# A change to a kernel

A Trainium2 kernel in raw Bass. Each change is traced through the code before it is run; then its result is given, and at the end why.

## The kernel

This version passes the check below. Parts that the changes do not touch are left out, as marked.

~~~python
import concourse.bass as bass
from concourse import mybir
from contextlib import ExitStack
F32 = mybir.dt.float32
F32R = mybir.dt.float32r
ALU = mybir.AluOpType
ACT = mybir.ActivationFunctionType
AX = mybir.AxisListType
P = 128
KIB = 1024
def gnn_lstm_kernel(nc, x, adj, W1, b1, g1, be1, W2, b2, g2, be2,
                    Wg0, bg0, Wg1, bg1, Wih, Whh, bih, bhh, out):
    B, N, D = x.shape
    TT = N // P
    HH = W1.shape[0] // P
    GB = 4
    NG = B // GB
    GC = GB * N
    BANK = 512
    CHUNKS = NG // 2
    CB = 2 * GB
    SKIP = Wih.shape[0]
    GATES = Wih.shape[1] // P
    RG = TT * GB
    EPS = 1e-5
    R_B1, R_G1, R_BE1 = 0, HH, 2 * HH
# ... lines 27 to 29 left out
    R_BG = R_BHH + SKIP * GATES
    ROWS = R_BG + 2
    ctx = ExitStack()
    with ctx:
# ... lines 34 to 41 left out
        NMAT = 2 * SKIP - 1
# ... lines 43 to 46 left out
        z1 = at("z1", [P, HH, NG, GC], F32, AT_Z)
        h_hi = at("h_hi", [P, CHUNKS, CB * N], F32R, AT_Z)
        h_lo = at("h_lo", [P, CHUNKS, CB * N], F32R, AT_Z + 32 * KIB)
        z2 = at("z2", [P, NG, GC], F32, AT_Z2)
        agg_hi = at("agg_hi", [P, 2, GC], F32R, AT_Z2)
        agg_lo = at("agg_lo", [P, 2, GC], F32R, AT_Z2 + 8 * KIB)
# ... lines 53 to 55 left out
        raw_2 = at("raw_2", [P, HH * P], F32, AT_Z2 + 28 * KIB)
        raw_g = at("raw_g", [P, 2, D], F32, AT_Z2 + 29 * KIB)
        raw_v = at("raw_v", [ROWS, D], F32, AT_Z2 + 31 * KIB)
        normed2 = at("normed2", [P, 2, TT, GB, D], F32, AT_Z2)
        w1_hi = at("w1_hi", [P, HH, P], F32R, AT_Z2 + 22 * KIB)
        w1_lo = at("w1_lo", [P, HH, P], F32R, AT_Z2 + 23 * KIB)
        adj_t = at("adj_t", [P, TT, N], F32, AT_Z2 + 24 * KIB)
        mid_hi = at("mid_hi", [P, CHUNKS, BANK], F32R, AT_Z2)
        mid_lo = at("mid_lo", [P, CHUNKS, BANK], F32R, AT_Z2 + 8 * KIB)
        cell = at("cell", [P, CHUNKS, BANK], F32, AT_Z2 + 16 * KIB)
# ... lines 66 to 68 left out
        wl_hi = at("wl_hi", [P, NMAT, GATES, P], F32R, AT_WL)
        wl_lo = at("wl_lo", [P, NMAT, GATES, P], F32R, AT_WL + NMAT * 2 * KIB)
        normed = at("normed", [P, 2, TT, GB, D], F32, AT_Y)
        y_col = at("y_col", [P, 2, GC], F32, AT_Y)
        s_hi = at("s_hi", [P, 2, GC], F32R, AT_S)
        s_lo = at("s_lo", [P, 2, GC], F32R, AT_S + 8 * KIB)
        r_hi = at("r_hi", [P, 2, GC], F32R, AT_R)
        r_lo = at("r_lo", [P, 2, GC], F32R, AT_R + 8 * KIB)
        gate = at("gate", [P, SLOTS, GATES, BANK], F32, AT_Y)
        st1 = at("st1", [P, HH, 2 * NG, 6], F32, AT_R + 15 * KIB)
        st2 = at("st2", [P, 2 * NG, 6], F32, AT_Y)
        w2_t = at("w2_t", [P, HH, P], F32, AT_R + 14 * KIB)
        raw_a = at("raw_a", [P, TT, N], F32, AT_Z + 48 * KIB)
        a_norm = at("a_norm", [P, TT, N], F32, AT_Z + 50 * KIB)
        raw_1 = at("raw_1", [P, HH, D], F32, AT_Z + 52 * KIB)
        ahat_t = at("ahat_t", [P, TT, N], F32, AT_Z + 54 * KIB)
        lnst1 = at("lnst1", [P, CHUNKS, 2 * RG, 6], F32, AT_Z + 60 * KIB)
        lnt1 = at("lnt1", [P, CHUNKS, 6, 2 * RG], F32, AT_Z + 62 * KIB)
        w1_t = at("w1_t", [P, HH, P], F32, AT_Z + 56 * KIB)
        s_t = at("s_t", [P, 2, GC], F32, AT_S)
        agg_t = at("agg_t", [P, 2, GC], F32, AT_Z2)
        raw_l = at("raw_l", [P, NMAT, GATES, D], F32, AT_R)
# ... lines 91 to 95 left out
        ident = sb("ident", [P, P])
# ... lines 97 to 102 left out
        vec = sb("vec", [P, ROWS])
        lbias = sb("lbias", [P, SKIP * GATES])
        mv = sb("mv", [P, 3, 2])
        sc_a = sb("sc_a", [P, 3])
        sh_a = sb("sh_a", [P, 3])
        deg = sb("deg", [P, 5, TT])
        bnt = sb("bnt", [P, 4, HH])
# ... lines 110 to 113 left out
        rstd1 = sb("rstd1", [P, CHUNKS, 2 * RG])
        shift1 = sb("shift1", [P, CHUNKS, 2 * RG])
        rstd = sb("rstd", [P, 2, RG])
        shift = sb("shift", [P, 2, RG])
        ps = ctx.enter_context(nc.psum_tensor("ps", [P, 8, BANK], F32))
        def both(first):
            return ps[:, first:first + 2, :].rearrange("p a c -> p (a c)")
        def sem(name):
            return ctx.enter_context(nc.semaphore(name))
        ld_adj, ld_w1, ld_w, ld_vec, ld_lstm = (sem(n) for n in ("ld_adj", "ld_w1", "ld_w", "ld_vec", "ld_lstm"))
        EARLY = 3
        LOADS = [(0, GB // 2), (GB // 2, GB // 2), (GB, GB)] + [(c * CB, CB) for c in range(1, CHUNKS)]
        ld_x = [sem(f"ld_x{n}") for n in range(len(LOADS))]
        BATCHES = [(g * GB, GB) for g in range(EARLY, 4)] + [(c * CB, CB) for c in range(2, CHUNKS)]
        FIRST_STATS = 2 * EARLY + len(BATCHES)
        FIRST_TILES = NG + EARLY
        FIRST_TAILS = NG - EARLY
        const_ready = sem("const_ready")
        adj_ps, adj_sb = sem("adj_ps"), sem("adj_sb")
        sums_ps = sem("sums_ps")
# ... lines 134 to 139 stand in the diff
        rs_ps = sem("rs_ps")
        rs_read = sem("rs_read")
        whole_bank = sem("whole_bank")
        seeded_1, seeded_2 = sem("seeded_1"), sem("seeded_2")
        ident_ready = sem("ident_ready")
        wl_ps, wl_head, wl_done = sem("wl_ps"), sem("wl_head"), sem("wl_done")
        step = sem("step")
        pstep = sem("pstep")
        var_ready, root_ready = sem("var_ready"), sem("root_ready")
        st_ready, stat_ready = sem("st_ready"), sem("stat_ready")
# ... lines 150 to 155 stand in the diff
        y_ready, y_ps, x1_ready = sem("y_ready"), sem("y_ps"), sem("x1_ready")
        n_ready, n_head, n_tail = sem("n_ready"), sem("n_head"), sem("n_tail")
        agg2_ps, agg2_head, agg2_tail = (sem(n) for n in ("agg2_ps", "agg2_head", "agg2_tail"))
        r_ps, r_head, r_tail = sem("r_ps"), sem("r_head"), sem("r_tail")
        u_ps, u_head, u_tail = sem("u_ps"), sem("u_head"), sem("u_tail")
        h_ps, h_head, h_tail = sem("h_ps"), sem("h_head"), sem("h_tail")
        gates_ps = sem("gates_ps")
        gates_sb = sem("gates_sb")
        c_ready, tc_ready, h_done = sem("c_ready"), sem("tc_ready"), sem("h_done")
        even_ready, odd_ready = sem("even_ready"), sem("odd_ready")
        out_ps, row_ready = sem("out_ps"), sem("row_ready")
        out_done = sem("out_done")
        ACT_TILES = RG // 4
        HB = GB // 2
        def half_rows(v, h):
            return v.rearrange("p (t b) -> p t b", b=GB)[:, :, h * HB:(h + 1) * HB]
        def half_tiles(v, h):
            return v[:, :, h * HB:(h + 1) * HB, :]
        def batch_rows(first, graphs):
            return slice(first % CB // GB * RG, (first % CB + graphs) // GB * RG)
        def half_of_group(v, h):
            return half_tiles(v.rearrange("p (t b d) -> p t b d", t=TT, b=GB), h)
        STEPS = []
        for w in range(1, SKIP + 1):
            windows = N // w
            parts = -(-windows * CB // BANK)
            for part in range(parts):
                first, end = (-(-windows * k // parts) for k in (part, part + 1))
                for s in range(w):
                    STEPS.append((w, s, first, end - first))
# ... lines 186 to 209 left out
        final_unit = (CHUNKS - 1, LAST)
        UNIT, PIECE, ROW_BANK = {}, {}, {}
# ... lines 212 to 232 left out
        def gate_half_at(f, half):
            return GATE_AT[UNIT[final_unit], f] + half * GATES
        def columns(half):
            return slice(half * (BANK // 2), (half + 1) * (BANK // 2))
# ... lines 237 to 240 left out
        def cell_of(c, n):
            w, s, first, count = STEPS[n]
            if w == 1:
                return gate[:, UNIT[c, n] % SLOTS, 0, 0:count * CB]
            return cell[:, c, 0:count * CB]
# ... lines 246 to 256 left out
        def _(sp):
            def load_x(n):
                first, graphs = LOADS[n]
                sp.dma_start(x_row[:, first:first + graphs, :, :],
                             x[first:first + graphs, :, :].rearrange("b (p t) d -> p b t d", t=TT)).then_inc(ld_x[n], 16)
# ... lines 262 to 270 left out
            for w in range(SKIP):
                sp.dma_start(raw_l[:, w, :, :], Wih[w].rearrange("(q p) d -> p q d", p=P)).then_inc(ld_lstm, 16)
            for w in range(1, SKIP):
                sp.dma_start(raw_l[:, SKIP + w - 1, :, :], Whh[w].rearrange("(q p) d -> p q d", p=P)).then_inc(ld_lstm, 16)
            for row, v in ((R_B1, b1), (R_G1, g1), (R_BE1, be1)):
                sp.dma_start(raw_v[row:row + HH, :], v.rearrange("(k p) -> k p", p=P)).then_inc(ld_vec, 16)
            for row, v in ((R_B2, b2), (R_G2, g2), (R_BE2, be2)):
                sp.dma_start(raw_v[row:row + 1, :], v.rearrange("(k p) -> k p", p=P)).then_inc(ld_vec, 16)
            for row, v in ((R_BG, bg0), (R_BG + 1, bg1)):
                sp.dma_start(raw_v[row:row + 1, :], v.rearrange("(k p) -> k p", p=P)).then_inc(ld_vec, 16)
            for row, v in ((R_BIH, bih), (R_BHH, bhh)):
                sp.dma_start(raw_v[row:row + SKIP * GATES, :], v.rearrange("w (q p) -> (w q) p", p=P)).then_inc(ld_vec, 16)
# ... lines 283 to 289 left out
        def _(pool):
            pool.memset(ident[:, :], 0.0).then_inc(const_ready, 1)
# ... lines 292 to 297 left out
            links = {"value": 0}
            def link(instruction):
                links["value"] = links["value"] + 1
                instruction.then_inc(pstep, 1)
                pool.wait_ge(pstep, links["value"])
# ... lines 303 to 333 left out
            for g in range(EARLY):
                c, k = divmod(g, 2)
                rows = slice(k * RG, (k + 1) * RG)
                for h in range(2):
# ... lines 338 to 341 left out
                    link(pool.tensor_tensor(root_, v, minus_half, ALU.pow))
# ... lines 343 to 351 left out
            for n, (first, graphs) in enumerate(BATCHES):
                c, rows = first // CB, batch_rows(first, graphs)
                half_r, v4, less_mean2 = (lnt1[:, c, t, rows] for t in (2, 4, 5))
                pool.wait_ge(st_ready, 2 * EARLY + n + 1)
                link(pool.tensor_tensor(half_r, v4, powers[:, 0:v4.shape[-1]], ALU.pow))
                pool.tensor_tensor(shift1[:, c, rows], less_mean2, half_r, ALU.mult)
                pool.tensor_scalar(rstd1[:, c, rows], half_r, 2.0, None, ALU.mult).then_inc(stat_ready, 1)
                pool.wait_ge(stat_ready, 2 * EARLY + n + 1)
                for g in range(first // GB, (first + graphs) // GB):
                    rows = slice(g % 2 * RG, (g % 2 + 1) * RG)
                    normalise(normed, EARLY + g, g, rstd1[:, c, rows], shift1[:, c, rows], max(0, g - 2 - EARLY + 1))
            root(1, bnt[:, 1, 0:HH], bnt[:, 0, 0:HH])
            root(2, bnt[:, 1, 0:1], bnt[:, 0, 0:1])
            for h in range(2):
# ... lines 366 to 368 left out
                link(pool.tensor_tensor(root_, v, minus_half, ALU.pow))
# ... lines 370 to 376 left out
            for g in range(1, NG):
# ... lines 378 to 381 left out
        def _(pe):
# ... lines 383 to 386 left out
            def aggregate(k, a_hi, a_lo, done, graphs=range(GB)):
                for b in graphs:
                    for m in range(TT):
                        rows = slice((m * GB + b) * D, (m * GB + b + 1) * D)
# ... lines 391 to 393 left out
            def early_aggregate(g):
                k = g % 2
                for h in range(2):
# ... lines 397 to 399 left out
                    for b in range(h * HB, (h + 1) * HB):
                        for m in range(TT):
                            rows = slice((m * GB + b) * D, (m * GB + b + 1) * D)
# ... lines 403 to 405 left out
            def early_product(g):
                for c in range(2):
                    cols = slice(c * BANK, (c + 1) * BANK)
                    pe.wait_ge(early_sb, 2 * g + c + 1)
                    for hh in range(HH):
                        if g:
                            pe.wait_ge(z1_sb, 2 * (g - 1) + hh + 1)
                        last = pe.matmul(ps[:, 4 + 2 * hh + c, :], w1_t[:, hh, :], agg_t[:, g % 2, cols],
                                         start=True, stop=True)
                        if c:
                            last.then_inc(z1_ps, 1)
            def weights_1(g, hh, c):
                cols = slice(c * BANK, (c + 1) * BANK)
                return three(ps[:, 4 + 2 * hh + c, :], w1_hi[:, hh, :], w1_lo[:, hh, :],
                             agg_hi[:, g % 2, cols], agg_lo[:, g % 2, cols], True, True)
            def aggregate_1(g):
                pe.wait_ge(n_tail, g - EARLY + 1)
                if g - 2 < EARLY:
                    pe.wait_ge(early_sb, 2 * (g - 2) + 2)
                else:
                    pe.wait_ge(agg_tail, g - 2 - EARLY + 1)
                aggregate(g % 2, ahat_hi, ahat_lo, agg_ps)
            def first_product(g):
                pe.wait_ge(agg_tail, g - EARLY + 1)
                for hh in range(HH):
                    pe.wait_ge(z1_sb, 2 * (g - 1) + hh + 1)
# ... lines 432 to 437 stand in the diff
                for n in range(TT):
                    last = pe.matmul(ps[:, 7, t:t + 1], raw_a[:, n, t:N:TT], ones[:, 0:1], start=n == 0, stop=n == TT - 1)
            last.then_inc(sums_ps, 1)
            for m in range(TT):
                for n in range(TT):
                    last = pe.transpose(ps[:, 0, m * N + n * P:m * N + (n + 1) * P],
                                        raw_a[:, n, m:N:TT], ident[:, :])
            last.then_inc(adj_ps, 1)
            pe.wait_ge(scaled, 1)
            for m in range(TT):
                for n in range(TT):
                    last = pe.transpose(ps[:, 4 + m, n * P:(n + 1) * P],
                                        a_norm[:, n, m:N:TT], ident[:, :])
                last.then_inc(ahat_ps, 1)
            pe.wait_ge(ld_w1, 16)
            for k in range(HH):
                last = pe.transpose(ps[:, 6, k * P:(k + 1) * P], raw_1[:, k, :], ident[:, :])
            last.then_inc(w1_ps, 1)
            pe.wait_ge(ahat_whole, TT)
            pe.wait_ge(adj_sb, 1)
            early_aggregate(0)
            pe.wait_ge(w1_whole, 1)
            for g in range(1, EARLY):
                early_product(g - 1)
                early_aggregate(g)
            pe.wait_ge(ahat_ready, 1)
            pe.wait_ge(w1_ready, 1)
            aggregate_1(EARLY)
            early_product(EARLY - 1)
# ... lines 467 to 476 stand in the diff
            last.then_inc(w2_ps, 1)
# ... lines 478 to 507 stand in the diff
                                     start=hh == 0, stop=hh == HH - 1, skip_group_check=True)
                last.then_inc(z2_ps, 1)
            pe.wait_ge(wl_done, 4)
            transpose_lstm(4, NMAT - 4)
            def rows_again(k, bank):
                for t in range(TT):
                    for b in range(GB):
                        last = pe.transpose(ps[:, bank + t, b * D:(b + 1) * D],
                                            y_col[:, k, b * N + t:(b + 1) * N:TT], ident[:, :])
                last.then_inc(y_ps, 1)
            for h in range(2):
                pe.wait_ge(y_ready, h + 1)
                for t in range(TT):
                    for b in range(HB):
                        first = (h * HB + b) * N + t
                        last = pe.transpose(ps[:, 4 + h, (t * HB + b) * D:(t * HB + b + 1) * D],
                                            y_col[:, 0, first:first + N - t:TT], ident[:, :])
                last.then_inc(y_ps, 1)
            pe.wait_ge(y_ready, 3)
            pe.wait_ge(z2_sb, 2 + NG)
# ... lines 528 to 531 left out
            pe.wait_ge(wl_done, NMAT)
# ... lines 533 to 547 left out
            def first_weights(i, k):
                pe.wait_ge(seeded_1, 2 * i + k + 1)
                for c in range(2):
                    pe.wait_ge(agg2_tail, 2 * (2 * i + k) + c + 1)
                    dst = ps[:, 4 + 2 * k + c, :]
                    cols = slice(c * BANK, (c + 1) * BANK)
                    three(dst, wg_hi[:, 0, :], wg_lo[:, 0, :], s_hi[:, k, cols], s_lo[:, k, cols],
                          False, True).then_inc(r_ps, 1)
            def second_weights(i, k, rows_too):
                if rows_too:
                    pe.wait_ge(x1_ready, 2 * i + 5 + k + 1)
                for n in range(GB * TT):
                    if n % 4 == 0:
                        pe.wait_ge(r_tail, 2 * (2 * i + k) + n // 4 + 1)
                    cols = slice(n // TT * N + n % TT, (n // TT + 1) * N, TT)
                    dst = ps[:, 2 * k + n // 4, (n % 4) * P:(n % 4 + 1) * P]
                    pe.matmul(dst, r_hi[:, k, cols], wg_hi[:, 1, :], start=True, stop=False, skip_group_check=True)
                    pe.matmul(dst, r_hi[:, k, cols], wg_lo[:, 1, :], start=False, stop=False, skip_group_check=True)
                    last = pe.matmul(dst, r_lo[:, k, cols], wg_hi[:, 1, :], start=False, stop=True, skip_group_check=True)
                    if n % 4 == 3:
                        last.then_inc(u_ps, 1)
            def second_aggregate(i, k):
                pe.wait_ge(seeded_2, 2 * i + k + 1)
                for b in range(GB):
                    if b % 2 == 0:
                        pe.wait_ge(u_tail, 2 * (2 * i + k) + b // 2 + 1)
                    for m in range(TT):
                        cols = slice(b * N + m * P, b * N + (m + 1) * P)
                        last = three(ps[:, 4 + 2 * k + b // 2, (b % 2) * N:(b % 2 + 1) * N],
                                     s_hi[:, k, cols], s_lo[:, k, cols],
# ... lines 578 to 615 left out
            def last_unit():
                c, n = final_unit
                w, s, first, count = STEPS[n]
# ... lines 619 to 633 left out
            def unit(c, n, within):
                w, s, first, count = STEPS[n]
                u = UNIT[c, n]
                cols = count * CB
                x_hi, x_lo = (seq(t, c, w, s, first, count) for t in (h_hi, h_lo))
                if w == 1:
                    pe.wait_ge(h_tail, 2 + (2 * c + 2 if u < 2 else NG))
                    if u == 1:
                        pe.wait_ge(h_tail, 2 + NG - 1)
# ... lines 643 to 692 left out
        def _(act):
            def normalise(dst, n, i, k, rstd_, shift_, tiles):
                for m in range(RG - tiles, RG):
                    t, b = divmod(m, GB)
                    last = act.activation(dst[:, k, t, b, :], x_row[:, i * CB + (k * GB + b), t, :], ACT.Identity,
                                          bias=shift_[:, m:m + 1], scale=rstd_[:, m:m + 1])
# ... lines 699 to 704 left out
            def rows_head(src, n, k):
                act.wait_ge(n_ready, n + 1)
                act.activation(s_hi[:, k, :], src[:, k, :, :, :].rearrange("p t b d -> p (t b d)"),
                               ACT.Relu).then_inc(n_head, 1)
            def early_rows(g, h):
# ... lines 710 to 714 left out
                for b in range(h * HB, (h + 1) * HB):
                    m = k * RG + GB + b
                    last = act.activation(normed[:, k, 1, b, :], x_row[:, g * GB + b, 1, :], ACT.Identity,
                                          bias=shift1[:, c, m:m + 1], scale=rstd1[:, c, m:m + 1])
                last.then_inc(n_act, 1)
            def early_rows_out(g, h):
# ... lines 721 to 725 left out
                act.activation(half_of_group(s_t[:, k, :], h), half_tiles(normed[:, k, :, :, :], h),
                               ACT.Relu).then_inc(n_head, 1)
            def early_aggregate_out(g, h):
                cols = slice(h * BANK, (h + 1) * BANK)
                act.wait_ge(early_ps, 2 * g + h + 1)
                act.activation(agg_t[:, g % 2, cols], ps[:, 2 * (g % 2) + h, :], ACT.Copy).then_inc(early_sb, 1)
            def aggregate_head(g):
                act.wait_ge(agg_ps, g - EARLY + 1)
                act.activation(agg_hi[:, g % 2, :], both(2 * (g % 2)), ACT.Copy).then_inc(agg_head, 1)
            def hidden(g):
                for hh in range(HH):
                    act.wait_ge(z1_ps, 2 * g + hh + 1)
                    act.activation(z1[:, hh, g, :], both(4 + 2 * hh), ACT.Copy).then_inc(z1_sb, 1)
            def next_rows_1(g):
                c, k = divmod(g, 2)
                batch = [n for n, (first, graphs) in enumerate(BATCHES) if first <= g * GB < first + graphs][0]
                act.wait_ge(stat_ready, 2 * EARLY + batch + 1)
                if g - 2 < EARLY:
                    act.wait_ge(n_head, 2 * (g - 2) + 2)
                else:
                    act.wait_ge(n_tail, g - 2 - EARLY + 1)
                rows = slice(k * RG, (k + 1) * RG)
                normalise(normed, EARLY + g, c, k, rstd1[:, c, rows], shift1[:, c, rows], ACT_TILES)
                if g - 2 < EARLY:
                    act.wait_ge(early_ps, 2 * (g - 2) + 2)
                else:
                    act.wait_ge(agg_ps, g - 2 - EARLY + 1)
                rows_head(normed, EARLY + g, k)
            act.wait_ge(adj_ps, 1)
            for m in range(TT):
                last = act.activation(adj_t[:, m, :].rearrange("p (j s) -> p s j", s=TT),
                                      ps[:, 0, m * N:(m + 1) * N].rearrange("p (s j) -> p s j", s=TT), ACT.Copy)
# ... lines 758 to 760 left out
            act.activation(ahat_t[:, 0, :].rearrange("p (j s) -> p s j", s=TT),
                           ps[:, 4, 0:N].rearrange("p (s j) -> p s j", s=TT), ACT.Identity,
                           scale=dinv[:, 0:1]).then_inc(ahat_whole, 1)
# ... lines 764 to 767 left out
            act.activation(w1_t[:, :, :].rearrange("p k c -> p (k c)"), ps[:, 6, 0:HH * P], ACT.Copy).then_inc(w1_whole, 1)
# ... lines 769 to 775 left out
            act.activation(w1_hi[:, :, :], w1_t[:, :, :], ACT.Copy).then_inc(w1_head, 1)
            act.wait_ge(ahat_whole, TT)
            act.activation(ahat_hi[:, :, :], ahat_t[:, :, :], ACT.Copy).then_inc(ahat_head, 1)
            for g in range(2, EARLY):
                hidden(g - 2)
                for h in range(2):
                    early_rows(g, h)
                    early_aggregate_out(g - 1, h)
                    early_rows_out(g, h)
            hidden(EARLY - 2)
            next_rows_1(EARLY)
            for h in range(2):
                early_aggregate_out(EARLY - 1, h)
            next_rows_1(EARLY + 1)
            for g in range(EARLY, NG):
                aggregate_head(g)
                if g == EARLY:
                    hidden(g - 1)
                if g + 2 < NG:
# ... lines 795 to 811 stand in the diff
            act.activation(z2[:, NG - 1, :], both(6), ACT.Copy).then_inc(z2_sb, 1)
            act.wait_ge(bn2_ready, 1)
            def batchnormed(i, k):
                if i:
                    act.wait_ge(y_ps, 2 * i + k)
                if 2 * i + k == NG - 1:
                    act.wait_ge(z2_sb, 2 + NG)
                act.activation(y_col[:, k, :], z2[:, 2 * i + k, :], ACT.Identity,
                               bias=sh_a[:, 2:3], scale=sc_a[:, 2:3]).then_inc(y_ready, 1)
            def tanh_c(c, n):
                w, s, first, count = STEPS[n]
                u, cols = UNIT[c, n], count * CB
                act.wait_ge(c_ready, u + 1)
                act.activation(gate[:, u % SLOTS, 2, 0:cols], cell_of(c, n), ACT.Tanh).then_inc(tc_ready, 1)
            def last_gates_in(before):
                c, n = final_unit
                u, w = UNIT[c, n], STEPS[n][0]
                act.wait_ge(h_done, u - SLOTS + 1)
                g_ = gate[:, u % SLOTS, :, :]
                def taken(f, half):
                    act.wait_ge(gates_ps, gate_half_at(f, half))
                    col = (w - 1) * GATES + f
                    act.activation(g_[:, f, columns(half)], ps[:, half_bank(f, half), 0:BANK // 2],
                                   ACT.Tanh if f == 2 else ACT.Sigmoid,
                                   bias=lbias[:, col:col + 1]).then_inc(gates_sb, 1)
# ... lines 837 to 851 left out
            def gates_in(c, n, before):
                w, s, first, count = STEPS[n]
                cols, u = count * CB, UNIT[c, n]
                if u >= SLOTS:
                    act.wait_ge(h_done, u - SLOTS + 1)
                for f in gates_of(n):
                    act.wait_ge(gates_ps, GATE_AT[u, f])
                    col = (w - 1) * GATES + f
                    act.activation(gate[:, u % SLOTS, f, 0:cols], ps[:, bank_of(u, f), 0:cols],
                                   ACT.Tanh if f == 2 else ACT.Sigmoid,
                                   bias=lbias[:, col:col + 1]).then_inc(gates_sb, 1)
                    if f == 2 and before:
                        tanh_c(*before)
            def aggregated_head(i, k):
                act.wait_ge(agg2_ps, 2 * i + k + 2)
                for c in range(2):
                    act.activation(s_hi[:, k, c * BANK:(c + 1) * BANK], ps[:, 2 * k + c, :], ACT.Copy).then_inc(agg2_head, 1)
            def first_weights_head(i, k):
                for c in range(2):
                    act.wait_ge(r_ps, 2 * (2 * i + k) + c + 1)
                    act.activation(r_hi[:, k, c * BANK:(c + 1) * BANK], ps[:, 4 + 2 * k + c, :], ACT.Relu).then_inc(r_head, 1)
            def seed(layer, k, done):
                act.activation(both(4 + 2 * k).rearrange("p (b t) -> p b t", b=GB),
                               bias_rows[:, layer, :].unsqueeze(1).broadcast_to((P, GB, N)), ACT.Copy).then_inc(done, 1)
# ... lines 876 to 884 left out
            def second_weights_head(i, k):
                for c in range(2):
                    act.wait_ge(u_ps, 2 * (2 * i + k) + c + 1)
                    act.activation(s_hi[:, k, c * BANK:(c + 1) * BANK], ps[:, 2 * k + c, :], ACT.Copy).then_inc(u_head, 1)
            def layers_head(i, k):
                act.wait_ge(h_ps, 2 * i + k + 1)
                act.activation(of_group(h_hi, i, k), by_node(4 + 2 * k), ACT.Relu).then_inc(h_head, 1)
# ... lines 892 to 916 left out
            for h in range(2):
                cols = slice(h * BANK, (h + 1) * BANK)
                act.activation(y_col[:, 0, cols], z2[:, 0, cols], ACT.Identity,
                               bias=sh_a[:, 2:3], scale=sc_a[:, 2:3]).then_inc(y_ready, 1)
            batchnormed(0, 1)
            for n in range(5, NMAT):
                lstm_head(n, ps[:, n % 4, :])
            for k in range(2):
                batchnormed(1, k)
            for h in range(2):
                act.wait_ge(stat_ready, FIRST_STATS + h + 1)
                for b in range(h * HB, (h + 1) * HB):
                    m = GB + b
                    last = act.activation(normed2[:, 0, 1, b, :], x_row[:, b, 1, :], ACT.Identity,
                                          bias=shift[:, 0, m:m + 1], scale=rstd[:, 0, m:m + 1])
# ... lines 932 to 934 left out
                act.activation(s_hi[:, 0, :].rearrange("p (t b d) -> p t b d", t=TT, b=GB)[:, :, h * HB:(h + 1) * HB, :],
                               half_tiles(normed2[:, 0, :, :, :], h), ACT.Relu).then_inc(n_head, 1)
# ... lines 937 to 959 left out
            for i in range(1, CHUNKS):
                graph_layers(i, i + 1 < CHUNKS, i + 3 < CHUNKS, i == 1)
# ... lines 962 to 972 left out
        def _(dve):
            for s in (z2_sb, h_tail):
                dve.sem_inc(s, 2)
            links = {"value": 0}
            def link(instruction):
                links["value"] = links["value"] + 1
                instruction.then_inc(step, 1)
                dve.wait_ge(step, links["value"])
            def split(head, tail, src):
                link(dve.tensor_copy(head, src))
                return dve.tensor_tensor(tail, src, head.bitcast(F32), ALU.subtract)
            def rows_tail(src, n, k):
                dve.wait_ge(n_head, n + 1)
                dve.scalar_tensor_tensor(out=s_lo[:, k, :], in0=src[:, k, :, :, :].rearrange("p t b d -> p (t b d)"),
                                         scalar=0.0, in1=s_hi[:, k, :].bitcast(F32), op0=ALU.max,
                                         op1=ALU.subtract).then_inc(n_tail, 1)
            def row_stats(i, k):
                for t in range(TT):
                    for b in range(GB):
                        last = dve.bn_stats(lnst[:, k, t * GB + b, :], x_row[:, i * CB + (k * GB + b), t, :])
# ... lines 993 to 1007 stand in the diff
                dve.wait_ge(root_ready, n + 1)
                link(dve.tensor_tensor(scale, root, gamma, ALU.mult))
                if width == 1:
                    dve.scalar_tensor_tensor(out=shift_, in0=d, scalar=scale, in1=beta, op0=ALU.mult,
                                             op1=ALU.add).then_inc(done, 1)
                else:
                    link(dve.tensor_tensor(d, d, scale, ALU.mult))
                    dve.tensor_tensor(shift_, d, beta, ALU.add).then_inc(done, 1)
            def row_tiles(g, graphs):
                ready = [n for n, (first, count) in enumerate(LOADS) if first <= g * GB + graphs[0] < first + count][0]
                dve.wait_ge(ld_x[ready], 16)
                c, k = divmod(g, 2)
                for b in graphs:
                    for t in range(TT):
                        last = dve.bn_stats(lnst1[:, c, k * RG + t * GB + b, :], x_row[:, g * GB + b, t, :])
                return last
            def early_stats(g, h):
                link(row_tiles(g, range(h * HB, (h + 1) * HB)))
            def early_affine(g, h):
                c, k = divmod(g, 2)
                rows = slice(k * RG, (k + 1) * RG)
                for t in range(TT):
                    for b in range(h * HB, (h + 1) * HB):
                        last = dve.bn_aggr(first_mv[:, t * GB + b, :], lnst1[:, c, k * RG + t * GB + b, :])
                link(last)
# ... lines 1033 to 1041 left out
            def batch_stats(n):
                first, graphs = BATCHES[n]
                for g in range(first // GB, (first + graphs) // GB):
                    last = row_tiles(g, range(GB))
                link(last)
                c, rows = first // CB, batch_rows(first, graphs)
# ... lines 1048 to 1052 left out
                link(dve.tensor_tensor(both_, stats[:, :, 2], stats[:, :, 5], ALU.add))
                dve.tensor_tensor(sq, diff, diff, ALU.mult)
                dve.tensor_scalar(less_mean2, mean2, -1.0, None, ALU.mult)
                link(dve.tensor_scalar(v4, both_, 4.0 / D, 4.0 * EPS, ALU.mult, ALU.add))
                dve.tensor_tensor(v4, v4, sq, ALU.add).then_inc(st_ready, 1)
            def aggregate_tail(g):
                dve.wait_ge(agg_head, g - EARLY + 1)
                dve.tensor_tensor(agg_lo[:, g % 2, :], both(2 * (g % 2)), agg_hi[:, g % 2, :].bitcast(F32),
                                  ALU.subtract).then_inc(agg_tail, 1)
            def hidden_stats(g):
                for hh in range(HH):
                    dve.wait_ge(z1_sb, 2 * g + hh + 1)
                    for c in range(2):
                        dve.bn_stats(st1[:, hh, 2 * g + c, :],
                                     z1[:, hh, g, c * BANK:(c + 1) * BANK]).then_inc(step, 1)
                        links["value"] = links["value"] + 1
# ... lines 1069 to 1072 left out
            for t in range(TT):
                last = dve.tensor_tensor(ahat_t[:, t, 0:P], raw_a[:, t, t:N:TT], ident[:, :], ALU.mult)
            link(last)
            link(dve.reduce_sum(diag, ahat_t[:, :, 0:P], axis=AX.X))
            link(dve.scalar_tensor_tensor(out=rest, in0=row, scalar=1.0, in1=diag, op0=ALU.add, op1=ALU.subtract))
# ... lines 1078 to 1082 left out
            for t in range(TT):
                block_ = raw_a[:, t, t:N:TT]
                last = dve.tensor_tensor(block_, block_, ident[:, :], ALU.add)
            link(last)
# ... lines 1087 to 1092 left out
            dve.tensor_scalar(ahat_t[:, 1, :].rearrange("p (j s) -> p s j", s=TT),
                              ps[:, 5, 0:N].rearrange("p (s j) -> p s j", s=TT), dinv[:, 1:2], None,
                              ALU.mult).then_inc(ahat_whole, 1)
            early_affine(0, 1)
            for g, h in [(g, h) for g in range(1, EARLY) for h in range(2)]:
                early_stats(g, h)
                early_affine(g, h)
            batch_stats(0)
            w1_parts()
            hidden_stats(0)
            batch_stats(1)
            hidden_stats(1)
            rows_tail(normed, EARLY + EARLY, EARLY % 2)
            batch_stats(2)
            rows_tail(normed, EARLY + EARLY + 1, (EARLY + 1) % 2)
            for g in range(EARLY, NG):
                aggregate_tail(g)
# ... lines 1110 to 1118 stand in the diff
            for layer in range(2):
                last = dve.tensor_scalar(bias_rows[:, layer, :], ps[:, 7, 0:N], vec[:, R_BG + layer:R_BG + layer + 1], None,
                                         ALU.mult)
            last.then_inc(rs_read, 1)
            dve.tensor_tensor(lbias[:, :], vec[:, R_BIH:R_BIH + SKIP * GATES], vec[:, R_BHH:R_BHH + SKIP * GATES], ALU.add)
            dve.tensor_copy(ident_r[:, :], ident[:, :])
            split(adj_hi[:, :, :], adj_lo[:, :, :], adj_t[:, :, :])
            dve.wait_ge(ld_w, 48)
            split(wg_hi[:, :, :], wg_lo[:, :, :], raw_g[:, :, :])
            def lstm_tail(n, bank):
                dve.wait_ge(wl_head, n + 1)
                dve.tensor_tensor(wl_lo[:, n, :, :].rearrange("p q c -> p (q c)"), bank,
                                  wl_hi[:, n, :, :].rearrange("p q c -> p (q c)").bitcast(F32),
                                  ALU.subtract).then_inc(wl_done, 1)
            def second_out(i, k):
                dve.wait_ge(z2_ps, 2 * i + k + 1)
                dve.tensor_copy(z2[:, 2 * i + k, :], both(4 + 2 * k)).then_inc(z2_sb, 1)
                dve.wait_ge(z2_sb, 2 + 2 * i + k + 1)
                for c in range(2):
                    dve.bn_stats(st2[:, 2 * (2 * i + k) + c, :],
                                 z2[:, 2 * i + k, c * BANK:(c + 1) * BANK]).then_inc(step, 1)
            with dve.Fori(0, CHUNKS - 1) as i:
# ... lines 1141 to 1143 left out
            second_out(CHUNKS - 1, 0)
            lstm_tail(CHUNKS - 1, ps[:, CHUNKS - 1, :])
            for c in range(2):
                dve.wait_ge(z2_ps, NG + c)
                dve.bn_stats(st2[:, 2 * NG - 2 + c, :], ps[:, 6 + c, :]).then_inc(last_stats, 1)
            links["value"] = links["value"] + NG * 2 - 2
            dve.wait_ge(step, links["value"])
            dve.wait_ge(last_stats, 2)
            batchnorm_affine(2, [st2[:, :, :]], HH, 1, (R_B2, R_G2, R_BE2), bn2_ready)
# ... lines 1153 to 1158 left out
            def first_half_group(h):
                dve.wait_ge(y_ps, h + 1)
                rows = x_row[:, h * HB:(h + 1) * HB, :, :].rearrange("p b t d -> p t b d")
                link(dve.tensor_tensor(rows, ps[:, 4 + h, :].rearrange("p (t b d) -> p t b d", t=TT, b=HB), rows, ALU.add))
                tiles = [t * GB + b for t in range(TT) for b in range(h * HB, (h + 1) * HB)]
                for m in tiles:
                    last = dve.bn_stats(lnst[:, 0, m, :], x_row[:, m % GB, m // GB, :])
                last.then_inc(x1_ready, 1)
                dve.wait_ge(x1_ready, h + 1)
                for m in tiles:
                    last = dve.bn_aggr(first_mv[:, m, :], lnst[:, 0, m, :])
                link(last)
# ... lines 1171 to 1183 left out
            def aggregated_tail(i, k):
                for c in range(2):
                    cols = slice(c * BANK, (c + 1) * BANK)
                    dve.wait_ge(agg2_head, 2 * (2 * i + k) + c + 1)
                    dve.tensor_tensor(s_lo[:, k, cols], ps[:, 2 * k + c, :], s_hi[:, k, cols].bitcast(F32),
                                      ALU.subtract).then_inc(agg2_tail, 1)
            def first_weights_tail(i, k):
                for c in range(2):
                    cols = slice(c * BANK, (c + 1) * BANK)
                    dve.wait_ge(r_head, 2 * (2 * i + k) + c + 1)
                    dve.scalar_tensor_tensor(out=r_lo[:, k, cols], in0=ps[:, 4 + 2 * k + c, :], scalar=0.0,
                                             in1=r_hi[:, k, cols].bitcast(F32), op0=ALU.max,
                                             op1=ALU.subtract).then_inc(r_tail, 1)
            def second_weights_tail(i, k):
                for c in range(2):
                    cols = slice(c * BANK, (c + 1) * BANK)
                    dve.wait_ge(u_head, 2 * (2 * i + k) + c + 1)
                    dve.tensor_tensor(s_lo[:, k, cols], ps[:, 2 * k + c, :], s_hi[:, k, cols].bitcast(F32),
# ... lines 1202 to 1259 left out
            def count(instruction):
                links["value"] = links["value"] + 1
                instruction.then_inc(step, 1)
                return links["value"]
            def result(c, n):
                w, s, first, count = STEPS[n]
# ... lines 1266 to 1276 left out
            def h_parts(c, n):
                w, s, first, windows = STEPS[n]
# ... lines 1279 to 1282 left out
            def head_of(c, n, h_there):
                hi, lo, h_ = h_parts(c, n)
                dve.wait_ge(step, h_there)
                return count(dve.tensor_copy(hi, h_))
            def tail_of(c, n, head_there):
                hi, lo, h_ = h_parts(c, n)
                dve.wait_ge(step, head_there)
# ... lines 1290 to 1312 left out
            def last_unit(before):
# ... lines 1314 to 1318 left out
                def new_cell(half, kept):
                    dve.wait_ge(step, kept)
# ... lines 1321 to 1348 left out
            for kind, *which in ORDER:
# ... lines 1350 to 1356 left out
                w, s, first, windows = STEPS[n]
                cols, u = windows * CB, UNIT[c, n]
# ... lines 1359 to 1380 left out
                if s:
                    dve.wait_ge(step, kept_there)
# ... lines 1383 to 1405 left out
~~~

## The check

Each version is built for the chip and then run in the instruction-level simulator with its race detector on. The run must end, and the outputs must be finite and agree with the reference within bounds. A version can fail by a data race, a semaphore race, a deadlock, NaN or inf, wrong values, a read of memory that it has not written, or a refusal by the build. The simulator fills memory that was never written with NaN and refuses most reads of bytes that still belong to an earlier tile.

## Change 1, to the kernel above

~~~diff
--- before.py
+++ after.py
@@ -134,6 +134,7 @@
         scaled, ahat_ps = sem("scaled"), sem("ahat_ps")
         ahat_head, ahat_ready = sem("ahat_head"), sem("ahat_ready")
         w1_ps, w1_head, w1_ready = sem("w1_ps"), sem("w1_head"), sem("w1_ready")
+        vec_read = sem("vec_read")
         vec_ps, w2_ps, w2_sb = sem("vec_ps"), sem("w2_ps"), sem("w2_sb")
         early_ps, early_sb = sem("early_ps"), sem("early_sb")
         w1_whole, ahat_whole = sem("w1_whole"), sem("ahat_whole")
@@ -150,6 +151,7 @@
         n_act = sem("n_act")
         agg_ps, agg_head, agg_tail = (sem(n) for n in ("agg_ps", "agg_head", "agg_tail"))
         z1_ps, z1_sb = sem("z1_ps"), sem("z1_sb")
+        last_ps, last_read = sem("last_ps"), sem("last_read")
         bn1_ready, bn2_ready = sem("bn1_ready"), sem("bn2_ready")
         hid_ready, z2_ps, z2_sb = sem("hid_ready"), sem("z2_ps"), sem("z2_sb")
         last_stats = sem("last_stats")
@@ -432,6 +434,11 @@
                     for c in range(2):
                         last = weights_1(g, hh, c)
                     last.then_inc(z1_ps, 1)
+            def transpose_lstm(first, count):
+                for n in range(first, first + count):
+                    for q in range(GATES):
+                        last = pe.transpose(ps[:, n % 4, q * P:(q + 1) * P], raw_l[:, n, q, :], ident[:, :])
+                    last.then_inc(wl_ps, 1)
             pe.wait_ge(const_ready, 3)
             pe.wait_ge(ld_adj, 16)
             for t in range(TT):
@@ -467,10 +474,17 @@
             for g in range(EARLY, NG - 1):
                 aggregate_1(g + 1)
                 first_product(g)
-            first_product(NG - 1)
             pe.wait_ge(ld_vec, 16 * 10)
+            pe.transpose(ps[:, 1, 0:ROWS], raw_v[:, :], ident[0:ROWS, 0:ROWS]).then_inc(vec_ps, 1)
+            pe.wait_ge(agg_tail, NG - EARLY)
+            for hh in range(HH):
+                pe.wait_ge(z1_sb, 2 * (NG - 2) + hh + 1)
+                for c in range(2):
+                    weights_1(NG - 1, hh, c).then_inc(last_ps, 1)
+            pe.wait_ge(ld_lstm, 16 * NMAT)
+            pe.wait_ge(vec_read, 1)
+            transpose_lstm(0, 4)
             pe.wait_ge(z1_sb, 2 * NG)
-            pe.transpose(ps[:, 5, 0:ROWS], raw_v[:, :], ident[0:ROWS, 0:ROWS]).then_inc(vec_ps, 1)
             pe.wait_ge(ld_w, 48)
             for k in range(HH):
                 last = pe.transpose(ps[:, 6, k * P:(k + 1) * P], raw_2[:, k * P:(k + 1) * P], ident[:, :])
@@ -478,30 +492,28 @@
             for m in range(TT):
                 last = pe.matmul(ps[:, 7, 0:N], ones[:, :], adj_t[:, m, :], start=m == 0, stop=m == TT - 1)
             last.then_inc(rs_ps, 1)
-            def transpose_lstm(first, count):
-                for n in range(first, first + count):
-                    for q in range(GATES):
-                        last = pe.transpose(ps[:, n % 4, q * P:(q + 1) * P], raw_l[:, n, q, :], ident[:, :])
-                    last.then_inc(wl_ps, 1)
-            pe.wait_ge(ld_lstm, 16 * NMAT)
-            transpose_lstm(0, 4)
             pe.wait_ge(w2_sb, 1)
             pe.wait_ge(rs_read, 1)
-            def second_product(i, k):
+            def second_product(i, k, halves):
                 pe.wait_ge(z2_sb, 2 * i + k + 1)
                 for hh in range(HH):
-                    pe.wait_ge(hid_ready, HH * (2 * i + k) + hh + 1)
+                    if not (halves and hh == 0):
+                        pe.wait_ge(hid_ready, 1 + HH * (2 * i + k) + hh + 1)
                     for c in range(2):
+                        if halves and hh == 0:
+                            pe.wait_ge(hid_ready, c + 1)
                         last = pe.matmul(ps[:, 4 + 2 * k + c, :], w2_t[:, hh, :],
                                          z1[:, hh, 2 * i + k, c * BANK:(c + 1) * BANK],
                                          start=hh == 0, stop=hh == HH - 1, skip_group_check=True)
                 last.then_inc(z2_ps, 1)
-            with pe.Fori(0, CHUNKS - 1) as i:
+            second_product(0, 0, True)
+            second_product(0, 1, False)
+            with pe.Fori(1, CHUNKS - 1) as i:
                 for k in range(2):
-                    second_product(i, k)
-            second_product(CHUNKS - 1, 0)
+                    second_product(i, k, False)
+            second_product(CHUNKS - 1, 0, False)
             pe.wait_ge(z2_sb, NG)
-            pe.wait_ge(hid_ready, HH * NG)
+            pe.wait_ge(hid_ready, 1 + HH * NG)
             for c in range(2):
                 for hh in range(HH):
                     last = pe.matmul(ps[:, 6 + c, :], w2_t[:, hh, :], z1[:, hh, NG - 1, c * BANK:(c + 1) * BANK],
@@ -795,17 +807,27 @@
                     next_rows_1(g + 2)
                 if g > EARLY:
                     hidden(g - 1)
-            hidden(NG - 1)
+            for hh in range(HH):
+                act.wait_ge(last_read, 2 * hh + 2)
+                act.activation(z1[:, hh, NG - 1, :], both(4 + 2 * hh), ACT.Copy).then_inc(z1_sb, 1)
             def lstm_head(n, bank):
                 act.wait_ge(wl_ps, n + 1)
                 act.activation(wl_hi[:, n, :, :].rearrange("p q c -> p (q c)"), bank, ACT.Copy).then_inc(wl_head, 1)
             act.wait_ge(bn1_ready, 1)
-            with act.Fori(0, CHUNKS) as i:
+            def hidden_relu(g, hh, cols):
+                v = z1[:, hh, g, cols]
+                act.activation(v, v, ACT.Relu, bias=sh_a[:, hh:hh + 1], scale=sc_a[:, hh:hh + 1]).then_inc(hid_ready, 1)
+            for c in range(2):
+                hidden_relu(0, 0, slice(c * BANK, (c + 1) * BANK))
+            hidden_relu(0, 1, slice(0, GC))
+            for hh in range(HH):
+                hidden_relu(1, hh, slice(0, GC))
+            lstm_head(0, ps[:, 0, :])
+            act.wait_ge(z1_sb, 2 * NG)
+            with act.Fori(1, CHUNKS) as i:
                 for k in range(2):
                     for hh in range(HH):
-                        v = z1[:, hh, 2 * i + k, :]
-                        act.activation(v, v, ACT.Relu, bias=sh_a[:, hh:hh + 1],
-                                       scale=sc_a[:, hh:hh + 1]).then_inc(hid_ready, 1)
+                        hidden_relu(2 * i + k, hh, slice(0, GC))
                 lstm_head(i, ps[:, i, :])
             lstm_head(4, ps[:, 0, :])
             act.wait_ge(last_stats, 2)
@@ -993,15 +1015,11 @@
                 last.then_inc(st_ready, 1)
             def batchnorm_affine(n, stats, first, width, rows, done):
                 for k, s in enumerate(stats):
-                    last = dve.bn_aggr(mv[:, first + k, :], s)
-                link(last)
+                    link(dve.bn_aggr(mv[:, first + k, :], s))
                 mean, var = mv[:, first:first + width, 0], mv[:, first:first + width, 1]
                 v, root, mu, d = (bnt[:, t, 0:width] for t in range(4))
                 scale, shift_ = sc_a[:, first:first + width], sh_a[:, first:first + width]
                 dve.tensor_scalar(v, var, EPS, None, ALU.add).then_inc(var_ready, 1)
-                if n == 1:
-                    dve.wait_ge(vec_ps, 1)
-                    link(dve.tensor_copy(vec[:, :], ps[:, 5, 0:ROWS]))
                 bias, gamma, beta = (vec[:, r:r + width] for r in rows)
                 link(dve.tensor_tensor(mu, mean, bias, ALU.add))
                 link(dve.tensor_tensor(d, bias, mu, ALU.subtract))
@@ -1110,9 +1128,18 @@
                 if g + 2 < NG:
                     rows_tail(normed, EARLY + g + 2, g % 2)
                 hidden_stats(g - 1)
-            hidden_stats(NG - 1)
-            dve.wait_ge(step, links["value"])
-            batchnorm_affine(1, [st1[:, hh, :, :] for hh in range(HH)], 0, HH, (R_B1, R_G1, R_BE1), bn1_ready)
+            dve.wait_ge(vec_ps, 1)
+            dve.tensor_copy(vec[:, :], ps[:, 1, 0:ROWS]).then_inc(vec_read, 1)
+            dve.wait_ge(vec_read, 1)
+            for hh in range(HH):
+                for c in range(2):
+                    dve.wait_ge(last_ps, 2 * hh + c + 1)
+                    last = dve.bn_stats(st1[:, hh, 2 * NG - 2 + c, :], ps[:, 4 + 2 * hh + c, :]).then_inc(last_read, 1)
+                dve.wait_ge(step, links["value"])
+                dve.wait_ge(last_read, 2 * hh + 2)
+                last = dve.bn_aggr(mv[:, hh, :], st1[:, hh, :, :])
+            link(last)
+            batchnorm_affine(1, [], 0, HH, (R_B1, R_G1, R_BE1), bn1_ready)
             dve.wait_ge(w2_ps, 1)
             dve.tensor_copy(w2_t[:, :, :], ps[:, 6, 0:HH * P].rearrange("p (k c) -> p k c", k=HH)).then_inc(w2_sb, 1)
             dve.wait_ge(rs_ps, 1)
~~~

### Trace

1. Hunks in order.
 - Hunks 1 and 2: new semaphores `vec_read`, `last_ps`, `last_read`.
 - Hunk 3: `transpose_lstm` is defined earlier in the PE block.
 - Hunk 4 (PE): the `vec` transpose moves from bank 5 to bank 1 and ahead of the last product. That product (banks 4 to 7) increments `last_ps` per bank. `transpose_lstm(0, 4)` (banks 0 to 3) moves before the `z1_sb` wait.
 - Hunk 5 (PE): `second_product` gains `halves`; group pair 0 is unrolled; `hid_ready` targets rise by one.
 - Hunk 6 (ACT): the last `z1` copies wait on `last_read`. ReLU work for groups 0 and 1 is unrolled, with one in halves, and a `z1_sb` wait precedes the loop.
 - Hunk 7 (DVE): `batchnorm_affine` links each `bn_aggr` and loses the `vec` copy.
 - Hunk 8 (DVE): `vec` is copied from bank 1; the last statistics read PSUM; the aggregation is inline.

2. Sizes. `lstm_head(i, ps[:, i, :])` followed by `lstm_head(4, ...)` points to CHUNKS = 4, so NG = 8. The slices of `ahat_t` and `ps[:, 5, 0:N]` fit TT = 2, N = 256, GC = 1024 and HH = 2. `raw_l` ending where `w2_t` starts (14 KiB) fits NMAT = 7. No buffer is added.

3. Is bank 1 free when `pe.transpose(ps[:, 1, 0:ROWS], ...)` runs? Aggregates use banks `2 * (g % 2)` and the next one, so group 6 used 0 and 1, and group 7 used 2 and 3. The loop's last `first_product(6)` waits `agg_tail` >= 6-3+1 = 4, which is DVE's `aggregate_tail(6)`. That instruction waited on `agg_head`, so ACT's read had also ended. Bank 1 has no reader left. The source `raw_v` is covered by `pe.wait_ge(ld_vec, 16 * 10)`: the printed loads number 3+3+2+2 = 10. Its bytes, at 31 KiB of AT_Z2, lie beyond `agg_lo`, which ends at 16 KiB.

4. Last product. `agg_tail` >= NG-EARLY = 5 is `aggregate_tail(7)`, so both parts of `agg_hi` and `agg_lo` exist. `z1_sb` >= 13 then 14 are ACT's `hidden(6)` copies out of banks 4,5 and 6,7. The four `weights_1` results raise `last_ps` to 1, 2, 3, 4 for banks 4, 5, 6, 7. DVE waits `2 * hh + c + 1`, the same four values. While DVE reads bank 4, PE writes bank 5, so the banks differ.

5. Can ACT and DVE meet in one bank? ACT's copy for hh=0 waits `last_read` >= 2, after which DVE has finished 4 and 5 and reads 6 and 7. The copy for hh=1 waits for 4, after which DVE reads none of them until `w2_ps`. PE's transposes into bank 6 stand behind `pe.wait_ge(z1_sb, 2 * NG)`, the sixteenth copy. There is no bank overlap.

6. LSTM transposes moved earlier. Banks 2 and 3 held aggregate 7, read before `agg_tail` = 5. Bank 1 holds `vec`, guarded by `pe.wait_ge(vec_read, 1)`. Bank 0 was freed in step 3. `raw_l` has `ld_lstm` >= 16*NMAT. Could this wait block forever? SP issues the `raw_l` DMAs before the `ld_vec` ones, and PE already requires `ld_vec`; so issue cannot depend on later PE work.

7. Cycle check across queues.
 - DVE before `vec_ps`: `aggregate_tail(7)`, then `hidden_stats(6)`, needing `z1_sb` 13 and 14. ACT produces those after `aggregate_head(7)`, from `first_product(6)`, which precedes the `vec` transpose on PE.
 - PE's last product needs `aggregate_tail(7)` and `hidden(6)`, both available without `vec_read`.
 - DVE's `last_ps` waits need only that product. ACT's `last_read` waits need only DVE. DVE reaches `bn1_ready` with no need of ACT's last copies.
 No cycle appears.

8. Inline statistics. Groups 0 to 6 have raised `step`, and `dve.wait_ge(step, links["value"])` covers them. `last_read` >= 2*hh+2 covers columns 14 and 15 of `st1[:, hh]`. So all sixteen records have completed before `bn_aggr`. Only the second `bn_aggr` gets a `link`: is `mv[:, 0, :]` ordered before `tensor_scalar(v, var, ...)`? The Trainium skill (PSUM page) calls the VectorE queue strict FIFO, so the earlier aggregation, same shape and same engine, finishes before the later one signals. Closed. `batchnorm_affine(1, [], ...)` skips an empty loop and no longer touches a name `last`, so nothing is undefined. `mv` rows 0 and 1 match `first` = 0, and n=2 still writes row 2. A `bn_stats` reading PSUM has one PSUM input, legal on VectorE by the PSUM page.

9. `vec` before use: DVE copies it, then waits its own `vec_read` before `bias, gamma, beta` are read. `bias_rows` and `lbias` come later. The removed `link` is gone from the Python counter too, so later `step` targets shift together, including `links["value"] + NG * 2 - 2`.

10. In-place ReLU on ACT. For groups 0 and 1, who orders the earlier ACT copies and the DVE statistics reads? DVE's `hidden_stats` waited on those `z1_sb` values, and the `step` wait finished its reads before `bn1_ready`, which ACT waits on. For group 7 DVE no longer reads `z1`, so that chain is missing; `act.wait_ge(z1_sb, 2 * NG)` before the loop over i = 1..3 supplies the completion. The only earlier ReLUs touch groups 0 and 1. Closed.

11. `hid_ready` by hand. ACT: group 0 hh 0 halves give 1 and 2, hh 1 gives 3; group 1 gives 4 and 5; group 2 gives 6 and 7; group 7 gives 16 and 17. PE: (0,0) hh 0 waits 1 at c=0 and 2 at c=1; hh 1 waits 1+0+1+1 = 3. Group 1 waits 4, 5. Middle, i=1 k=0: 1+4+0+1 = 6, then 7. Group 6 waits 14, 15. The last waits 1 + HH*NG = 17. Every target matches.

12. Loop splits. PE covers pairs 0 statically, 1 and 2 in `Fori(1, CHUNKS - 1)`, then (3,0) and group 7. `z2_sb` starts at 2 from DVE, so groups 0 and 1 pass with 1 and 2, and group 2 needs 3 from `second_out(0, 0)`. Banks 4 and 5 for group 0 are free by `z1_sb` 16; 6 and 7 for group 1 by `w2_sb` and `rs_read`. ACT runs `lstm_head` 0 statically, then 1 to 3, so `wl_head` counts the same. DVE's loop body is partly left out but not changed.

13. Overlays. `z1[1, 7]` lies on `lnst1` and `lnt1` (60 to 64 KiB of AT_Z). Its write now waits on `last_read`, behind all the group statistics, so it is no earlier in the dependence order. `wl_hi` is still first written after `bn1_ready`; AT_WL's value is left out, but PE reads still pending by then are `raw_l`, `raw_2` and `adj_t`, placed on AT_R and AT_Z2.

14. Weighing. No fault was met. The riskiest new access is the ACT in-place ReLU of group 7 now that DVE no longer reads it, closed by `act.wait_ge(z1_sb, 2 * NG)`; next is PE's rewrite of bank 1, closed by `pe.wait_ge(vec_read, 1)`. The arithmetic is the same. The forecast is a pass, with residual doubt in the omitted lines.

Verdict before the run: it passes the check (chance of passing: 90 in 100).

### Result

The version passed the check. It also gave the right result on a Trainium2 chip.

## Why change 1 passed

A near version failed with a data race:

~~~text
PsumBankConflict: PSUM bank conflict (core 0): Activation READ(ps) and the earlier DVE READ(ps) both use PSUM bank 4, partitions 0-31, and nothing orders them: the earlier instruction is DVE instruction #173 and engine Activation is only synchronized with DVE instructions through #168.
Prior Instruction I-4779 : DVE BNStats wait:S[last_ps]>=1 out=[dt.float32@st1_82_set+84:[[192, 128], [1, 6]]] in=[dt.float32@ps_set+2048:[[4096, 128], [1, 512]]]  update:S[last_read]++1
[cut]
~~~

From that version to this one (the hunks that bear on the fault; 8 others are left out):

~~~diff
--- before.py
+++ after.py
@@ -808,5 +809,5 @@
                     hidden(g - 1)
             for hh in range(HH):
-                act.wait_ge(last_ps, 2 * hh + 2)
+                act.wait_ge(last_read, 2 * hh + 2)
                 act.activation(z1[:, hh, NG - 1, :], both(4 + 2 * hh), ACT.Copy).then_inc(z1_sb, 1)
             def lstm_head(n, bank):
~~~

The easiest place to break was a PSUM bank read by two engines. DVE's new statistics, `dve.bn_stats(st1[:, hh, 2 * NG - 2 + c, :], ps[:, 4 + 2 * hh + c, :])`, read the banks that ACT copies with `both(4 + 2 * hh)`. `act.wait_ge(last_read, 2 * hh + 2)` keeps them apart: both statistics of a pair must complete before ACT touches that pair.

The near version had `act.wait_ge(last_ps, 2 * hh + 2)`. That waits only for the matmuls, and `last_ps` also releases DVE. Its message names the pair directly: an Activation read of bank 4 against DVE #173, a BNStats waiting `last_ps>=1` and incrementing `last_read`; ACT was synchronized with DVE only through #168. The input offset 2048 is 4 banks of 512 elements, so bank 4.

The rule comes from the message and from the Trainium skill's PSUM page: two engines in one bank and quadrant conflict, reads against reads included. By that page the two reads would also raise an error on a chip if they overlapped there; no chip run of the near version is shown.

Two other lines of change 1 also hold here: `pe.wait_ge(vec_read, 1)` protects bank 1 before it is rewritten, and `act.wait_ge(z1_sb, 2 * NG)` completes the last copies before their in-place ReLU. Whether the near version had these two lines is not shown, because 8 hunks are left out.

The trace in hindsight. The forecast was right. Step 5 decided it, with `last_read` >= 2 and then 4; step 11's counts, ending at 17, also recount correctly.

Step 13 is false in "PE reads still pending by then are `raw_l`, `raw_2` and `adj_t`": PE can also be reading `ident`, `w2_t` and `z1`, since `second_product` may start on the halves issued before `lstm_head(0, ...)`. `z1` lies at AT_Z, outside the two regions named.

Step 8 takes completion from a page that states only FIFO queues; the intervening `last_read` wait and the linked second `bn_aggr` give firmer support. Step 2's sizes are inferred, and steps 12 and 13 lean on left-out lines (the DVE loop body, AT_WL). The pass settles those for the simulator, and the chip result was right.

To carry over. When a second engine starts reading a PSUM bank directly, check that the other engine's read waits on the first reader's completion and not only on the matmul that feeds both, because two reads of one bank and quadrant already conflict.
